# A change to a kernel

A Trainium2 kernel in raw Bass. Each change is traced through the code before it is run; then its result is given, and at the end why.

## The inputs

From the reference program:

~~~python
kernel_name = 'mk_decoder_preln_d1_seqx_r4_4e9f67'
~~~

The reference program's inputs, by name, type and shape:

~~~text
x: float32 [32, 256, 256]
ctx_1024: float32 [32, 256, 256]
fside_Bx16xSxS2_0: float32 [32, 16, 256, 256]
fside_SxS2_0: float32 [256, 256]
mask_BxS2_bf0: bool [32, 256]
L0_attn_Wq: float32 [1024, 256]
L0_attn_Wk: float32 [128, 256]
L0_attn_Wv: float32 [128, 256]
L0_attn_Wo: float32 [256, 1024]
L0_xattn_Wq: float32 [256, 256]
L0_xattn_bq: float32 [256]
L0_xattn_Wk: float32 [256, 256]
L0_xattn_bk: float32 [256]
L0_xattn_Wv: float32 [256, 256]
L0_xattn_bv: float32 [256]
L0_xattn_Wo: float32 [256, 256]
L0_xattn_bo: float32 [256]
L0_ffn_gate_w: float32 [8, 256]
L0_ffn_lb_bias: float32 [8]
L0_ffn_w1: float32 [8, 256, 256]
L0_ffn_w2: float32 [8, 256, 256]
L0_ffn_cfc: float32 [256, 256]
L0_ffn_cproj: float32 [256, 256]
~~~

## The kernel

This version passes the check below. Parts that the changes do not touch are left out, as marked.

~~~python
from contextlib import ExitStack
import concourse.bass as bass
from concourse import mybir
F32 = mybir.dt.float32
F16 = mybir.dt.float16
U32 = mybir.dt.uint32
U8 = mybir.dt.uint8
ALU = mybir.AluOpType
ACT = mybir.ActivationFunctionType
AX = mybir.AxisListType
P = 128
BATCHES, T, D = 32, 256, 256
CT = T // P
CD = D // P
AH, AD = 8, 128
BH, BD = 16, 16
NE = 8
# ... lines 18 to 23 stand in the diff
W_UP = 64.0
R_UP = 4.0
H_UP = R_UP * R_UP
MASKED = -3.0e38
# ... lines 28 to 37 stand in the diff
XO0 = WO0 + AH * D
W10 = XO0 + CD * D
W20 = W10 + NX * CD * HID
# ... lines 41 to 43 left out
NC = IO0 + NE
STAGE = 1024
# ... lines 46 to 48 left out
ORDERS = {name: order(text) for name, text in dict(
# ... lines 50 to 62 left out
    scalar="""
        c_sq:8@4 a_n:1@1 a_s:2@1 a_q:3@1 a_pt:1@1 a_n:2@1 b_o:0@3 a_s:3@1 a_pv:0@1 a_s:4@1 a_n:3@1 a_pt:2@1
        a_s:5@1 a_pv:1@1 a_n:4@1 a_s:6@1 c_ln:0@3 a_pt:3@1 a_n:5@1 c_T:0@3 b_s:0@2 a_pv:2@1 w_split:7@1 b_p:0@2
        a_pt:4@1 c_gate:0@3 b_v:0@2 c_f1:0@3 b_s:1@2 c_sq:0@3 b_p:1@2 c_f1:1@3 a_n:6@1 b_s:2@2 c_sq:1@3 b_p:2@2
# ... lines 67 to 89 stand in the diff
        b_pv:11@4 b_pv:12@4 b_kv:0@3 a_s:1@2 c_f2:7@5 b_pv:13@4 a_s:2@2 a_pt:0@2 a_q:3@2 a_s:3@2 b_pv:14@4
        b_pv:15@4 a_pt:1@2 a_pv:0@2 a_s:4@2 b_o:0@4 c_f2:8@5 a_s:5@2 b_wo:0@4 a_pt:2@2 a_s:6@2 a_pv:1@2 b_kv:1@3
        a_pt:3@2 b_s:0@3 c_T:0@4 b_s:1@3 a_pv:2@2 a_pt:4@2 c_gate:0@4 c_f1:0@4 a_s:7@2 b_s:2@3 c_f1:1@4 a_pv:3@2
# ... lines 93 to 97 left out
def after(batch, per_batch, n):
    if isinstance(batch, int):
# ... lines 100 to 106 stand in the diff
            return ctx.enter_context(nc.sbuf_tensor(name, shape, dt))
        def bank(name):
            return ctx.enter_context(nc.psum_tensor(name, [P, 512], F32))
        def sem(name):
            return ctx.enter_context(nc.semaphore(name))
        wh = sb("w_hi", [P, NW], F16)
        wl = sb("w_lo", [P, NW], F16)
        cst = sb("constants", [P, NC])
        ident = cst[:, ID0:ID0 + P]
        tri = cst[:, TRI0:TRI0 + 256]
# ... lines 117 to 119 left out
        half_mask = sb("half_mask", [P, CT * T])
        pad = sb("key_padding", [P, T // 4], U32)
        b_mask = sb("b_mask", [P, CT * T])
        bq = sb("bq", [P, CD])
        bq_half = sb("bq_half", [P, CD])
# ... lines 125 to 135 left out
        acc = sb("acc", [P, CT, D])
        ln = {}
        for st in "abc":
# ... lines 139 to 148 left out
        a_q = sb("a_qT", [P, 2, 2, T])
        a_qh = sb("a_qT_hi", [P, AH, T], F16)
        a_ql = sb("a_qT_lo", [P, AH, T], F16)
        a_t = sb("a_neg_scores", [P, 2, 384])
        a_p = sb("a_probs", [P, DEPTH, 384])
        a_pTh = sb("a_probsT_hi", [P, 2, 384], F16)
        a_pTl = sb("a_probsT_lo", [P, 2, 384], F16)
# ... lines 156 to 158 left out
        a_oh = sb("a_oT_hi", [P, AH, T], F16)
        a_ol = sb("a_oT_lo", [P, AH, T], F16)
# ... lines 161 to 166 left out
        b_q2 = sb("b_qT_hi_lo", [P, 2, CD, T], F16)
        q_stack = sb("q_stack", [P, PAIRS, T], F16)
# ... lines 169 to 183 stand in the diff
        c_r = sb("c_relu", [P, 2, 2 * T])
        c_h = sb("c_hidden", [P, 2 * T])
        c_hh = sb("c_hidden_hi", [P, 2, 2 * T], F16)
# ... lines 187 to 196 left out
        g_we = sb("g_weights", [P, CT, NE])
        ps_as, ps_apt, ps_am = bank("ps_a_scores"), bank("ps_a_probsT"), bank("ps_a_misc")
# ... lines 199 to 205 stand in the diff
        s_xln, s_xres, s_ctx = sem("x_ln_loaded"), sem("x_res_loaded"), sem("ctx_loaded")
        s_out = sem("out_stored")
# ... lines 208 to 216 left out
        s_xl = {st: sem(f"{st}_xT_lo_ready") for st in "abc"}
        a_kv_ps, a_kv_ok, a_vl_ok = sem("a_kv_in_psum"), sem("a_kv_ready"), sem("a_v_lo_ready")
        a_kh_ok, a_kl_ok = sem("a_k_hi_ready"), sem("a_k_lo_ready")
        a_q_ps, a_q_ok = sem("a_q_in_psum"), sem("a_q_ready")
        a_qh_ok, a_ql_ok = sem("a_q_hi_ready"), sem("a_q_lo_ready")
        a_s_ps, a_t_ok, a_e_ok = sem("a_scores_in_psum"), sem("a_neg_scores_ready"), sem("a_exp_ready")
        a_i_ok, a_n_ok = sem("a_inv_ready"), sem("a_probs_ready")
        a_pt_ps, a_pth_ok, a_pt_ok = sem("a_probsT_in_psum"), sem("a_probsT_hi_ready"), sem("a_probsT_ready")
        a_pv_ps, a_oh_ok, a_o_ok = sem("a_pv_in_psum"), sem("a_oT_hi_ready"), sem("a_oT_ready")
# ... lines 226 to 230 left out
        b_vh_ok, b_vl_ok = sem("b_v_hi_ready"), sem("b_v_lo_ready")
        b_k_dram, b_q_dram = sem("b_k_hi_lo_stored"), sem("b_q_hi_lo_stored")
# ... lines 233 to 239 stand in the diff
        b_oh_ok, b_o_ok = sem("b_oT_hi_ready"), sem("b_oT_ready")
        b_res_ok, b_wo_ps, x2_ok = sem("x1_bo_ready"), sem("b_wo_in_psum"), sem("x2_ready")
        c_g_ps, c_gd, c_ex = sem("c_logits_in_psum"), sem("c_gate_steps"), sem("c_gate_exp")
        c_f1_ps, c_r_ok, c_sq_ok = sem("c_hidden_in_psum"), sem("c_relu_ready"), sem("c_square_ready")
        c_hh_ok, c_h_ok = sem("c_hidden_hi_ready"), sem("c_hidden_ready")
# ... lines 245 to 253 stand in the diff
            return 16 * (n // SLOTS + 1)
# ... lines 255 to 261 left out
        def iterations(eng, engine, steps):
            for i in range(BATCHES + LAGS):
                walk(engine, steps, i)
# ... lines 265 to 283 stand in the diff
                    sp.wait_ge(s_lo, n - SLOTS + 1)
                    if n < N_PIECES:
                        a, z = pieces[n]
                        sp.dma_start(bias[:, slot, 0:z - a], wpair_d[:, a:z]).then_inc(s_stage[slot], 16)
                    else:
                        sp.dma_start(bias[:, slot, :], bias_d[n - N_PIECES]).then_inc(s_bias[slot], 16)
            def a_ln(b, _):
# ... lines 291 to 355 left out
            sp.wait_ge(s_out, 16 * BATCHES)
        @block.gpsimd
        def _(gp):
            gp.memset(minus_half[:, :], -0.5).then_inc(s_fix, 1)
            gp.memset(eps[:, :], EPS).then_inc(s_fix, 1)
# ... lines 361 to 370 stand in the diff
                    gp.wait_ge(s_var[st], after(b, 2, 2))
                    gp.tensor_tensor(L["ve"][:, :], L["mv"][:, :, 1], eps[:, :], ALU.add).then_inc(s_ve[st], 1)
                    gp.tensor_tensor(L["nmean"][:, :], zeros[:, 0:CT], L["mv"][:, :, 0],
                                     ALU.subtract).then_inc(s_ve[st], 1)
                    gp.wait_ge(s_ve[st], after(b, 2, 2))
                    gp.wait_ge(s_xn[st], after(b, 2, 0))
# ... lines 377 to 382 stand in the diff
                gp.wait_ge(a_s_ps, after(b, AH, 0))
                gp.tensor_tensor(a_kl[:, :], a_k[:, :], a_kh[:, :], ALU.subtract).then_inc(a_kl_ok, 1)
            def a_q_lo(b, r):
                gp.wait_ge(a_qh_ok, after(b, 4, r + 1))
                gp.wait_ge(a_s_ps, after(b, AH, 2 * r + 2 - AH))
# ... lines 388 to 402 left out
            def b_split_q(b, _):
# ... lines 404 to 406 left out
                gp.tensor_tensor(b_q2[:, 1, :, :], b_qf[:, :, :], b_q2[:, 0, :, :], ALU.subtract).then_inc(b_ql_ok, 1)
# ... lines 408 to 414 stand in the diff
                if j == 0:
                    gp.wait_ge(b_m_ok, after(b, 1, 1))
                if j % 2 == 0:
                    gp.wait_ge(s_bias[slot], after(b, 32, 16 * (p // SLOTS + 1)))
                part = bias[:, slot, (j % 2) * 512:(j % 2) * 512 + 512]
# ... lines 420 to 441 left out
        def _(act):
            def w_hi(n):
                a, z = pieces[n]
                act.wait_ge(s_stage[n % SLOTS], stage_count(n))
                act.activation(wh[:, a:z], bias[:, n % SLOTS, 0:z - a], ACT.Copy, scale=W_UP).then_inc(s_hi, 1)
# ... lines 447 to 456 stand in the diff
                    act.wait_ge(s_nmr[st], after(b, 1, 1))
                    act.wait_ge(s_lnT[st], after(b, 1, 0))
                    for c in range(CT):
                        act.activation(L["xn"][:, c, :], x[:, c, :], ACT.Identity, bias=L["nmr"][:, c:c + 1],
                                       scale=L["rstd"][:, c:c + 1]).then_inc(s_xn[st], 1)
                return step
            def ln_hi(st, free_sem, per_batch):
                def step(b, _):
                    L = ln[st]
                    act.wait_ge(s_lnT[st], after(b, 1, 1))
                    act.wait_ge(free_sem, after(b, per_batch, 0))
                    act.activation(L["hi"][:, :, :], ln_bank[st][:, :].rearrange("p (k t) -> p k t", k=CD),
# ... lines 469 to 474 stand in the diff
                act.wait_ge(a_pv_ps, after(b, AH, 0))
                act.activation(a_vh[:, :, :], ps_am[:, T:2 * T].rearrange("p (c d) -> p c d", c=CT), ACT.Copy,
                               scale=1.0 / W_UP).then_inc(a_kv_ok, 1)
                act.wait_ge(a_kv_ok, after(b, 2, 1))
                act.wait_ge(a_s_ps, after(b, AH, 0))
# ... lines 480 to 484 left out
            def a_s(b, h):
# ... lines 486 to 490 left out
                act.activation(a_p[:, d, 128:384], a_t[:, u, 128:384], ACT.Exp, bias=a_mx[:, u, 1:2], scale=-1.0,
                               accum_out=a_sum[:, d, 1:2]).then_inc(a_e_ok, 1)
            def a_n(b, h):
                u = h % DEPTH
                act.wait_ge(a_i_ok, after(b, AH, h + 1))
                act.activation(a_p[:, u, 0:128], a_p[:, u, 0:128], ACT.Copy, scale=a_inv[:, u, 0:1])
                act.activation(a_p[:, u, 128:384], a_p[:, u, 128:384], ACT.Copy,
                               scale=a_inv[:, u, 1:2]).then_inc(a_n_ok, 1)
# ... lines 499 to 509 stand in the diff
                for m in range(CD):
# ... lines 511 to 516 stand in the diff
                    act.activation(b_q2[:, 0, m, :], ps_c1[:, m * T:(m + 1) * T], ACT.Identity, bias=bq_half[:, m:m + 1],
                                   scale=B_HALF / W_UP).then_inc(b_qh_ok, 1)
# ... lines 519 to 541 stand in the diff
                act.wait_ge(b_wo_ps, after(b, 1, 0))
                act.activation(b_oh[:, :, :], ps_bm[:, :].rearrange("p (m t) -> p m t", m=CD),
                               ACT.Copy).then_inc(b_oh_ok, 1)
            def c_gate(b, _):
                act.wait_ge(c_gd, after(b, GATE_STEPS, 1))
                act.wait_ge(c_gd, after(b, GATE_STEPS, 0))
                act.activation(g_ex[:, :, :], g_lg[:, :, :], ACT.Exp, scale=-1.0).then_inc(c_ex, 1)
            def c_f1(b, e):
# ... lines 550 to 556 stand in the diff
                act.activation(c_hh[:, e % 2, :], c_r[:, e % 2, :], ACT.Square).then_inc(c_hh_ok, 1)
            iterations(act, "scalar", dict(w_split=w_split,
                                           a_T=ln_hi("a", a_q_ps, 4), b_T=ln_hi("b", b_q_ps, 1), c_T=ln_hi("c", c_f1_ps, NX),
                                 a_ln=ln_xn("a", x_ln), b_ln=ln_xn("b", x1), c_ln=ln_xn("c", x2),
                                 a_kv=a_kv, a_q=a_q_hi, a_s=a_s, a_n=a_n, a_pt=a_pt, a_pv=a_pv, b_kv=b_kv, b_q=b_q,
                                 b_v=b_v_hi, b_s=b_s, b_p=b_p_hi, b_o=b_o_hi, c_gate=c_gate, c_f1=c_f1, c_sq=c_sq))
        @block.vector
        def _(dve):
            def w_lo(n):
                dve.wait_ge(s_hi, n + 1)
                a, z = pieces[n]
                dve.scalar_tensor_tensor(out=wl[:, a:z], in0=bias[:, n % SLOTS, 0:z - a], scalar=W_UP,
                                         in1=wh[:, a:z], op0=ALU.mult, op1=ALU.subtract).then_inc(s_lo, 1)
# ... lines 570 to 580 stand in the diff
                    if part == 0:
# ... lines 582 to 591 left out
            def ln_lo(st):
                def step(b, _):
                    L = ln[st]
# ... lines 595 to 604 left out
            def a_kv(b, _):
                dve.wait_ge(a_kv_ok, after(b, 2, 2))
                dve.wait_ge(a_pv_ps, after(b, AH, 0))
                dve.scalar_tensor_tensor(out=a_vl[:, :, :], in0=ps_am[:, T:2 * T].rearrange("p (c d) -> p c d", c=CT),
                                         scalar=1.0 / W_UP, in1=a_vh[:, :, :], op0=ALU.mult,
                                         op1=ALU.subtract).then_inc(a_vl_ok, 1)
# ... lines 611 to 627 stand in the diff
                u = h % 2
# ... lines 629 to 637 stand in the diff
                u = h % DEPTH
                dve.wait_ge(a_e_ok, after(b, AH, h + 1))
                dve.reciprocal(a_inv[:, u, :], a_sum[:, u, :]).then_inc(a_i_ok, 1)
# ... lines 641 to 647 left out
            def b_k_copy(b, _):
                dve.wait_ge(b_kh_ok, after(b, 2, 2))
                dve.wait_ge(b_kl_ok, after(b, 1, 0))
                for m in range(CD):
                    dve.tensor_scalar(b_kf[:, m, :], ps_c1[:, m * T:(m + 1) * T], 1.0 / W_UP, bk[:, m:m + 1],
                                      ALU.mult, ALU.add).then_inc(b_kf_ok, 1)
            def b_q_copy(b, _):
                dve.wait_ge(b_qh_ok, after(b, 2, 2))
                dve.wait_ge(b_ql_ok, after(b, 1, 0))
                for m in range(CD):
# ... lines 658 to 663 stand in the diff
                    last = dve.scalar_tensor_tensor(out=b_mask[:, c * T:(c + 1) * T], in0=pad[:, :].bitcast(U8),
# ... lines 665 to 667 left out
            def b_s(b, j):
                u = j % 2
                slot = (j // 2) % SLOTS
                dve.wait_ge(b_s_ps, after(b, BH, j + 1))
                dve.wait_ge(b_c_ok, after(b, BH, j + 1))
                dve.wait_ge(b_e_ok, after(b, BH, j - 1))
# ... lines 674 to 698 stand in the diff
                dve.wait_ge(b_wo_ps, after(b, 1, 0))
                dve.tensor_tensor(b_ol[:, :, :], ps_bm[:, :].rearrange("p (m t) -> p m t", m=CD),
                                  b_oh[:, :, :], ALU.subtract).then_inc(b_o_ok, 1)
            def b_wo(b, _):
# ... lines 703 to 708 left out
            def c_gate(b, part):
# ... lines 710 to 761 left out
                else:
# ... lines 763 to 766 left out
                    last.then_inc(c_gd, 1)
            def c_f2(b, e):
# ... lines 769 to 775 stand in the diff
                dve.wait_ge(c_a_ok, after(b, NX, e))
# ... lines 777 to 783 stand in the diff
            iterations(dve, "vector", dict(w_split=w_split,
# ... lines 785 to 797 stand in the diff
            def pair_product(out, stat, mov, full=False, chunks=CD):
                parts = [("h", "h"), ("h", "l"), ("l", "h")] + ([("l", "l")] if full else [])
                for k in range(chunks):
                    for n, (s, m) in enumerate(parts):
                        last = pe.matmul(out, stat(s, k), mov(m, k), start=(k == 0 and n == 0),
                                         stop=(k == chunks - 1 and n == len(parts) - 1))
                return last
            def w(part, at, width):
                return (wh if part == "h" else wl)[:, at:at + width]
            def tokens(st):
                L = ln[st]
# ... lines 809 to 811 left out
            def ln_T(st):
                def step(b, _):
                    L = ln[st]
# ... lines 815 to 822 left out
                    for k in range(CD):
                        for c in range(CT):
                            last = pe.transpose(ln_bank[st][:, k * T + c * P:k * T + (c + 1) * P],
                                                L["xn"][:, c, k * P:(k + 1) * P], ident)
                    last.then_inc(s_lnT[st], 1)
# ... lines 828 to 833 stand in the diff
                    last = pair_product(ps_am[:, T + c * AD:T + (c + 1) * AD], lambda s, k: ta(s, k, c * P, P),
# ... lines 835 to 875 stand in the diff
                pe.wait_ge(a_o_ok, after(b, AH, AH))
# ... lines 877 to 903 left out
            def b_s(b, j):
# ... lines 905 to 932 stand in the diff
                last.then_inc(b_oT_ps, 1)
            def b_wo(b, _):
# ... lines 935 to 949 left out
            def c_f1(b, e):
                weights(b, W10 + (e + 1) * CD * HID)
# ... lines 952 to 971 stand in the diff
                last.then_inc(c_f2_ps, 1)
            iterations(pe, "tensor", dict(a_T=ln_T("a"), b_T=ln_T("b"), c_T=ln_T("c"),
                                a_kv=a_kv, a_q=a_qp, a_s=a_s, a_pt=a_pt, a_pv=a_pv, a_wo=a_wo, b_kv=b_kv, b_q=b_q,
                                b_s=b_s, b_pv=b_pv, b_o=b_o_T, b_wo=b_wo, c_gate=c_gate, c_f1=c_f1,
                                c_f2=c_f2))
def constants():
    import numpy as np
    cst = np.zeros((P, NC), np.float32)
# ... lines 980 to 991 left out
def kernel(**inputs):
# ... lines 993 to 996 left out
    def chunks(m):
# ... lines 998 to 1004 stand in the diff
    wpair += [chunks(a["L0_ffn_cproj"].T)] + [chunks(a["L0_ffn_w2"][e].T) for e in range(NE)]
    wpair += [chunks(a["L0_ffn_gate_w"].T)]
    cst = constants()
# ... lines 1008 to 1034 left out
~~~

## The check

Each version is built for the chip and then run in the instruction-level simulator with its race detector on. The run must end, and the outputs must be finite and agree with the reference within bounds. A version can fail by a data race, a semaphore race, a deadlock, NaN or inf, wrong values, a read of memory that it has not written, or a refusal by the build. The simulator fills memory that was never written with NaN and refuses most reads of bytes that still belong to an earlier tile.

## Change 1, to the kernel above

~~~diff
--- before.py
+++ after.py
@@ -18,6 +18,8 @@
 NX = NE + 1
 HID = 256
 PAIRS = BH // 2
+VW = 2 * BD + 1
+GROUPS = [(0, 6), (6, 11), (11, 16)]
 DEPTH = 4
 RING = 4
 SLOTS = 4
@@ -28,10 +30,10 @@
 EPS = 1e-5
 A_SCALE = 1.0 / float(AD) ** 0.5
 B_HALF = 0.5 / float(BD) ** 0.5
-WQ0 = 0
-WK0 = WQ0 + CD * AH * AD
+WK0 = 0
 WV0 = WK0 + CD * AD
-XQ0 = WV0 + CD * AD
+WQ0 = WV0 + CD * AD
+XQ0 = WQ0 + CD * AH * AD
 XK0 = XQ0 + CD * D
 XV0 = XK0 + CD * D
 WO0 = XV0 + CD * D
@@ -67,23 +69,21 @@
         c_f1:2@3 a_pv:3@1 a_pt:5@1 b_s:3@2 c_sq:2@3 b_p:3@2 c_f1:3@3 a_s:7@1 b_s:4@2 a_pv:4@1 b_p:4@2
         w_split:8@1 c_f1:4@3 c_sq:3@3 b_s:5@2 b_p:5@2 c_f1:5@3 a_pt:6@1 b_s:6@2 a_pv:5@1 b_p:6@2 a_n:7@1
         c_sq:4@3 b_s:7@2 c_f1:6@3 w_split:9@1 b_p:7@2 a_pv:6@1 a_pt:7@1 b_s:8@2 b_p:8@2 a_pv:7@1 w_split:10@1
-        a_ln:0@0 c_sq:5@3 b_s:9@2 b_p:9@2 c_f1:7@3 b_s:10@2 w_split:11@1 b_p:10@2 c_sq:6@3 b_s:11@2 w_split:12@1
-        b_p:11@2 a_T:0@0 w_split:13@1 c_f1:8@3 w_split:14@1 b_s:12@2 w_split:15@1 b_p:12@2 w_split:3@0 a_kv:0@0
+        w_split:0@0 w_split:1@0 a_ln:0@0 w_split:2@0 c_sq:5@3 b_s:9@2 b_p:9@2 c_f1:7@3 b_s:10@2 w_split:11@1 b_p:10@2 c_sq:6@3 b_s:11@2 w_split:12@1
+        b_p:11@2 a_T:0@0 w_split:3@0 w_split:13@1 c_f1:8@3 w_split:14@1 b_s:12@2 w_split:15@1 b_p:12@2 a_kv:0@0
         b_ln:0@1 b_s:13@2 b_p:13@2 w_split:4@0 b_T:0@1 a_q:0@0 w_split:5@0 c_sq:7@3 b_s:14@2 w_split:6@0
         b_p:14@2 b_q:0@1 a_q:1@0 b_s:15@2 b_p:15@2 a_s:0@0 b_kv:0@1 a_n:0@0 a_s:1@0 a_q:2@0 a_pt:0@0""",
-    vector="""
-        w_split:3@2 b_k:0@3 c_f2:7@5 a_s:2@2 a_r:1@2 a_pt:0@2 a_q:3@2 a_s:3@2 b_n:0@4 a_r:2@2 w_split:4@2
+    vector=""" b_k:0@3 c_f2:7@5 a_s:2@2 a_r:1@2 a_pt:0@2 a_q:3@2 a_s:3@2 b_n:2@4 a_r:2@2 w_split:4@2
         a_s:4@2 a_pt:1@2 b_o:0@4 c_f2:8@5 a_r:3@2 a_s:5@2 a_pv:0@2 w_split:5@2 b_wo:0@4 c_ln:0@4 a_r:4@2
         c_ln:1@4 a_s:6@2 a_pt:2@2 a_ln:0@1 b_kv:0@3 a_r:5@2 a_pv:1@2 b_s:0@3 a_pt:3@2 a_r:6@2 c_T:0@4 b_s:1@3
         c_gate:0@4 c_gate:1@4 w_split:6@2 a_pv:2@2 c_gate:2@4 b_p:0@3 c_gate:3@4 c_gate:4@4 a_pt:4@2 c_gate:5@4
         b_s:2@3 c_gate:6@4 c_gate:7@4 b_p:1@3 c_gate:8@4 c_gate:9@4 c_gate:10@4 c_gate:11@4 c_gate:12@4 b_s:3@3
-        b_p:2@3 c_f2:0@4 b_s:4@3 a_s:7@2 a_pv:3@2 a_ln:1@1 b_p:3@3 c_f2:1@4 b_s:5@3 a_pt:5@2 b_p:4@3 a_r:7@2
+        b_p:2@3 c_f2:0@4 b_s:4@3 a_s:7@2 a_pv:3@2 a_ln:1@1 w_split:0@1 w_split:1@1 b_p:3@3 c_f2:1@4 b_s:5@3 a_pt:5@2 b_p:4@3 a_r:7@2
         c_f2:2@4 b_s:6@3 a_pv:4@2 w_split:7@2 b_p:5@3 b_s:7@3 a_pt:6@2 a_pv:5@2 b_p:6@3 b_s:8@3 w_split:8@2
-        c_f2:3@4 b_s:9@3 b_p:7@3 a_pv:6@2 a_pt:7@2 b_s:10@3 w_split:9@2 a_pv:7@2 w_split:10@2 b_p:8@3
-        w_split:11@2 b_p:9@3 c_f2:4@4 w_split:12@2 b_s:11@3 b_p:10@3 a_wo:0@2 b_s:12@3 b_ln:0@2 b_p:11@3 a_T:0@1
+        c_f2:3@4 b_s:9@3 b_p:7@3 a_pv:6@2 a_pt:7@2 b_s:10@3 b_n:0@3 w_split:9@2 a_pv:7@2 w_split:10@2 b_p:8@3
+        w_split:11@2 b_p:9@3 c_f2:4@4 w_split:12@2 b_s:11@3 b_p:10@3 a_wo:0@2 b_s:12@3 b_ln:0@2 b_p:11@3 a_T:0@1 w_split:2@1 w_split:3@1
         b_ln:1@2 b_s:13@3 c_f2:5@4 b_p:12@3 w_split:13@2 a_kv:0@1 b_s:14@3 b_mask:0@2 a_q:0@1 b_p:13@3 b_T:0@2
-        c_f2:6@4 a_q:1@1 b_s:15@3 w_split:14@2 b_p:14@3 b_q:0@2 a_s:0@1 a_q:2@1 w_split:15@2 b_p:15@3 a_r:0@1
-        b_r:0@3 a_s:1@1""",
+        c_f2:6@4 a_q:1@1 b_s:15@3 b_n:1@3 w_split:14@2 b_p:14@3 b_q:0@2 a_s:0@1 a_q:2@1 w_split:15@2 b_p:15@3 a_r:0@1 a_s:1@1""",
     tensor="""
         a_pv:7@3 c_f2:4@5 b_s:11@4 a_wo:0@3 b_s:12@4 c_f1:8@5 a_T:0@2 b_pv:7@4 b_s:13@4 c_f2:5@5 a_kv:0@2
         b_s:14@4 b_pv:8@4 c_f2:6@5 a_q:0@2 b_T:0@3 b_pv:9@4 b_pv:10@4 b_s:15@4 a_q:1@2 b_q:0@3 a_s:0@2 a_q:2@2
@@ -100,7 +100,6 @@
         return max(batch * per_batch + n, 0)
     return batch * per_batch + n
 N_PIECES = (NW + STAGE - 1) // STAGE
-A_PIECES = -(-XQ0 // STAGE)
 def build(nc, x_d, ctx_d, bias_d, mask_d, pad_d, wpair_d, cst_d, bq_d, bk_d, bv_d, bo_d, lb_d, stk_d, out_d):
     with ExitStack() as ctx:
         def sb(name, shape, dt=F32):
@@ -169,15 +168,14 @@
         k_even = sb("k_stack_even", [P, PAIRS, T], F16)
         k_odd = sb("k_stack_odd", [P, PAIRS, T], F16)
         b_vf = sb("b_v", [P, CT, D])
-        b_vh = sb("b_v_hi", [P, CT, D], F16)
-        b_vl = sb("b_v_lo", [P, CT, D], F16)
+        b_v3 = sb("b_v_lo_hi_one", [P, CT, BH, VW + 1], F16)
         bias = sb("bias", [P, SLOTS, 2 * CT * T])
         b_t = sb("b_neg_scores", [P, 2, CT, T])
         b_p2 = sb("b_probs_hi_lo", [P, DEPTH, CT, 2, T], F16)
         b_pT = sb("b_probsT_hi_lo", [P, RING, CT, 2, CT, P], F16)
         b_mx = sb("b_neg_max", [P, 2, CT])
-        b_sum = sb("b_sum", [P, CT, BH])
         b_inv = sb("b_inv", [P, CT, BH])
+        b_a = sb("b_out_sum", [P, CT, 6, BD])
         b_o = sb("b_out", [P, CT, D])
         b_oh = sb("b_oT_hi", [P, CD, T], F16)
         b_ol = sb("b_oT_lo", [P, CD, T], F16)
@@ -199,7 +197,7 @@
         ps_bs, ps_bp, ps_bm = bank("ps_b_scores"), bank("ps_b_probs"), bank("ps_b_misc")
         ps_c1, ps_c2 = bank("ps_c_hidden"), bank("ps_c_out")
         ln_bank = {"a": ps_am, "b": ps_c1, "c": ps_c1}
-        s_cst = sem("consts_loaded")
+        s_tab, s_cst = sem("tables_loaded"), sem("consts_loaded")
         s_stage = [sem(f"stage_loaded{n}") for n in range(SLOTS)]
         s_hi, s_lo, s_fix = sem("w_hi_ready"), sem("w_lo_ready"), sem("pool_setup_ready")
         s_bias = [sem(f"bias_loaded{n}") for n in range(SLOTS)]
@@ -233,7 +231,7 @@
         b_kst_ok, b_qst_ok = sem("b_k_stack_loaded"), sem("b_q_stack_loaded")
         b_c_ok = sem("b_bias_mask_ready")
         b_s_ps, b_t_ok, b_e_ok = sem("b_scores_in_psum"), sem("b_neg_scores_ready"), sem("b_exp_ready")
-        b_i_ok = sem("b_inv_ready")
+        b_i_ok, b_ab_ok = sem("b_inv_ready"), sem("b_out_sum_ready")
         b_ph_ok, b_p_ok = sem("b_probs_hi_ready"), sem("b_probs_hi_lo_ready")
         b_pT_ok = [sem(f"b_probsT_loaded{n}") for n in range(RING)]
         b_pv_ps, b_of_ok, b_oT_ps = sem("b_pv_in_psum"), sem("b_out_ready"), sem("b_oT_in_psum")
@@ -245,9 +243,30 @@
         c_f2_ps, c_a_ok = sem("c_out_in_psum"), sem("c_acc_ready")
         s_carry = sem("carrier")
         GATE_STEPS = 18
+        def first(b):
+            return isinstance(b, int) and b == 0
+        def final(b):
+            return isinstance(b, int) and b == BATCHES - 1
+        def a_q_bank(b, r):
+            return ps_c1 if first(b) and r % 2 == 0 else ps_am
+        def a_s_bank(b, h):
+            return ps_bs if first(b) and h % 2 else ps_as
+        def a_pt_bank(b, h):
+            return ps_bp if first(b) and h % 2 else ps_apt
+        def a_pv_bank(b, h):
+            return (ps_c2 if h % 2 else ps_bm) if first(b) else ps_am
+        def b_s_bank(b, j):
+            return ps_as if final(b) and j % 2 else ps_bs
+        def b_p_bank(b, j):
+            return ps_apt if final(b) and j % 2 else ps_bp
+        def c_f1_bank(b, e):
+            return ps_am if final(b) and e % 2 else ps_c1
+        def c_f2_bank(b, e):
+            return ps_bs if final(b) and e % 2 == 0 else ps_c2
         pieces = [(n * STAGE, min(NW, (n + 1) * STAGE)) for n in range(N_PIECES)]
-        N_CONST = 7
-        FIX = 7
+        N_CONST = 6
+        CLEARED = 6
+        FIX = CLEARED + 2
         def carry_waits(eng):
             eng.sem_inc(s_carry, 1)
         def stage_count(n):
@@ -265,19 +284,19 @@
         block = ctx.enter_context(nc.Block())
         @block.sync
         def _(sp):
-            sp.dma_start(cst[:, :], cst_d).then_inc(s_cst, 16)
             sp.dma_start(x_ln[:, :, :], x_d[0]).then_inc(s_xln, 16)
+            sp.dma_start(cst[:, :], cst_d).then_inc(s_tab, 16)
+            for n in range(SLOTS):
+                a, z = pieces[n]
+                sp.dma_start(bias[:, n, 0:z - a], wpair_d[:, a:z]).then_inc(s_stage[n], 16)
+            sp.dma_start(half_mask[:, :], mask_d).then_inc(s_cst, 16)
             sp.dma_start(bq[:, :], bq_d).then_inc(s_cst, 16)
             sp.dma_start(bk[:, :], bk_d).then_inc(s_cst, 16)
             sp.dma_start(bv[:, :], bv_d).then_inc(s_cst, 16)
             sp.dma_start(bo[:, :], bo_d).then_inc(s_cst, 16)
             sp.dma_start(lb[:, :], lb_d).then_inc(s_cst, 16)
-            sp.dma_start(half_mask[:, :], mask_d).then_inc(s_cst, 16)
             sp.dma_start(ctx_f[:, :, :], ctx_d[0]).then_inc(s_ctx, 16)
             sp.dma_start(pad[:, :], pad_d[0]).then_inc(s_pad, 16)
-            for n in range(SLOTS):
-                a, z = pieces[n]
-                sp.dma_start(bias[:, n, 0:z - a], wpair_d[:, a:z]).then_inc(s_stage[n], 16)
             def w_load(b, n):
                 if isinstance(b, int) and b == 0:
                     slot = n % SLOTS
@@ -361,10 +380,12 @@
             gp.memset(zeros[:, :], 0.0).then_inc(s_fix, 1)
             gp.memset(k_even[:, :, :], 0.0).then_inc(s_fix, 1)
             gp.memset(k_odd[:, :, :], 0.0).then_inc(s_fix, 1)
-            gp.wait_ge(s_cst, 16 * N_CONST)
-            gp.tensor_scalar(half_mask[:, :], half_mask[:, :], 0.5, None, ALU.mult).then_inc(s_fix, 1)
-            gp.tensor_scalar(bq_half[:, :], bq[:, :], B_HALF, None, ALU.mult).then_inc(s_fix, 1)
-            gp.wait_ge(s_fix, FIX)
+            gp.memset(b_v3[:, :, :, 2 * BD:VW], 1.0).then_inc(s_fix, 1)
+            gp.wait_ge(s_fix, CLEARED)
+            def halves():
+                gp.wait_ge(s_cst, 16 * N_CONST)
+                gp.tensor_scalar(half_mask[:, :], half_mask[:, :], 0.5, None, ALU.mult).then_inc(s_fix, 1)
+                gp.tensor_scalar(bq_half[:, :], bq[:, :], B_HALF, None, ALU.mult).then_inc(s_fix, 1)
             def ln_rstd(st):
                 def step(b, _):
                     L = ln[st]
@@ -377,6 +398,8 @@
                     gp.tensor_tensor(L["rstd"][:, :], L["ve"][:, :], minus_half[:, :], ALU.pow).then_inc(s_rstd[st], 1)
                     gp.wait_ge(s_rstd[st], after(b, 1, 1))
                     gp.tensor_tensor(L["nmr"][:, :], L["nmean"][:, :], L["rstd"][:, :], ALU.mult).then_inc(s_nmr[st], 1)
+                    if st == "a" and isinstance(b, int) and b == 0:
+                        halves()
                 return step
             def a_kv(b, _):
                 gp.wait_ge(a_kh_ok, after(b, 1, 1))
@@ -408,7 +431,10 @@
             def b_v_lo(b, _):
                 gp.wait_ge(b_vh_ok, after(b, 1, 1))
                 gp.wait_ge(b_pv_ps, after(b, BH, 0))
-                gp.tensor_tensor(b_vl[:, :, :], b_vf[:, :, :], b_vh[:, :, :], ALU.subtract).then_inc(b_vl_ok, 1)
+                for c in range(CT):
+                    last = gp.tensor_tensor(b_v3[:, c, :, 0:BD], b_vf[:, c, :].rearrange("p (h d) -> p h d", d=BD),
+                                            b_v3[:, c, :, BD:2 * BD], ALU.subtract)
+                last.then_inc(b_vl_ok, 1)
             def b_comb(b, j):
                 p = j // 2
                 slot = p % SLOTS
@@ -447,10 +473,6 @@
             def w_split(b, n):
                 if isinstance(b, int) and b == 0:
                     w_hi(n)
-            for n in range(A_PIECES):
-                w_hi(n)
-            act.wait_ge(s_cst, 16 * N_CONST)
-            act.wait_ge(s_fix, FIX)
             def ln_xn(st, x):
                 def step(b, _):
                     L = ln[st]
@@ -469,6 +491,8 @@
                                    ACT.Copy).then_inc(s_xh[st], 1)
                 return step
             def a_kv(b, _):
+                if isinstance(b, int) and b == 0:
+                    act.wait_ge(s_tab, 16)
                 act.wait_ge(a_kv_ps, after(b, 1, 1))
                 act.wait_ge(a_kl_ok, after(b, 1, 0))
                 act.activation(a_k[:, :], ps_am[:, 0:T], ACT.Identity, bias=pe_first, scale=1.0 / W_UP).then_inc(a_kv_ok, 1)
@@ -499,11 +523,11 @@
             def a_pt(b, h):
                 act.wait_ge(a_pt_ps, after(b, AH, h + 1))
                 act.wait_ge(a_pv_ps, after(b, AH, h - 1))
-                act.activation(a_pTh[:, h % 2, :], ps_apt[:, 0:384], ACT.Copy).then_inc(a_pth_ok, 1)
+                act.activation(a_pTh[:, h % 2, :], a_pt_bank(b, h)[:, 0:384], ACT.Copy).then_inc(a_pth_ok, 1)
             def a_pv(b, h):
                 act.wait_ge(a_pv_ps, after(b, AH, h + 1))
                 act.wait_ge(a_wo_ps, after(b, 1, 0))
-                act.activation(a_oh[:, h, :], ps_am[:, 0:T], ACT.Copy).then_inc(a_oh_ok, 1)
+                act.activation(a_oh[:, h, :], a_pv_bank(b, h)[:, 0:T], ACT.Copy).then_inc(a_oh_ok, 1)
             def b_kv(b, _):
                 act.wait_ge(b_k_ps, after(b, 1, 1))
                 act.wait_ge(b_k_dram, after(b, 64, 0))
@@ -511,6 +535,9 @@
                     act.activation(b_k2[:, 0, m, :], ps_c1[:, m * T:(m + 1) * T], ACT.Identity, bias=bk[:, m:m + 1],
                                    scale=1.0 / W_UP).then_inc(b_kh_ok, 1)
             def b_q(b, _):
+                if isinstance(b, int) and b == 0:
+                    act.wait_ge(s_cst, 16 * N_CONST)
+                    act.wait_ge(s_fix, FIX)
                 act.wait_ge(b_q_ps, after(b, 1, 1))
                 act.wait_ge(b_q_dram, after(b, 64, 0))
                 for m in range(CD):
@@ -519,23 +546,25 @@
             def b_v_hi(b, _):
                 act.wait_ge(b_vf_ok, after(b, 1, 1))
                 act.wait_ge(b_pv_ps, after(b, BH, 0))
-                act.activation(b_vh[:, :, :], b_vf[:, :, :], ACT.Copy).then_inc(b_vh_ok, 1)
+                for c in range(CT):
+                    last = act.activation(b_v3[:, c, :, BD:2 * BD], b_vf[:, c, :].rearrange("p (h d) -> p h d", d=BD),
+                                          ACT.Copy)
+                last.then_inc(b_vh_ok, 1)
             def b_s(b, j):
                 u = j % 2
                 act.wait_ge(b_t_ok, after(b, BH, j + 1))
-                act.wait_ge(b_p_ok, after(b, BH, j))
-                if j == 0:
-                    act.wait_ge(b_i_ok, after(b, 1, 0))
-                act.activation(ps_bp[:, 0:T], b_t[:, u, 0, :], ACT.Exp, bias=b_mx[:, u, 0:1], scale=-1.0,
-                               accum_out=b_sum[:, 0, j:j + 1])
-                act.activation(ps_bp[:, T:2 * T], b_t[:, u, 1, :], ACT.Exp, bias=b_mx[:, u, 1:2], scale=-1.0,
-                               accum_out=b_sum[:, 1, j:j + 1]).then_inc(b_e_ok, 1)
+                if final(b) and j == 1:
+                    act.wait_ge(a_pt_ok, BATCHES * AH)
+                act.wait_ge(b_p_ok, after(b, BH, max(j - 1, 0) if final(b) else j))
+                bank_p = b_p_bank(b, j)
+                act.activation(bank_p[:, 0:T], b_t[:, u, 0, :], ACT.Exp, bias=b_mx[:, u, 0:1], scale=-1.0)
+                act.activation(bank_p[:, T:2 * T], b_t[:, u, 1, :], ACT.Exp, bias=b_mx[:, u, 1:2], scale=-1.0).then_inc(b_e_ok, 1)
             def b_p_hi(b, j):
                 act.wait_ge(b_e_ok, after(b, BH, j + 1))
                 free = b * BH + j - DEPTH
                 if free >= 0:
                     act.wait_ge(b_pT_ok[free % RING], 16 * (free // RING + 1))
-                act.activation(b_p2[:, j % DEPTH, :, 0, :], ps_bp[:, :].rearrange("p (c t) -> p c t", c=CT),
+                act.activation(b_p2[:, j % DEPTH, :, 0, :], b_p_bank(b, j)[:, :].rearrange("p (c t) -> p c t", c=CT),
                                ACT.Copy).then_inc(b_ph_ok, 1)
             def b_o_hi(b, _):
                 act.wait_ge(b_oT_ps, after(b, 1, 1))
@@ -550,7 +579,7 @@
                 act.wait_ge(c_f1_ps, after(b, NX, e + 1))
                 act.wait_ge(c_sq_ok, after(b, NX, e - 1))
                 act.wait_ge(c_hh_ok, after(b, NX, e - 1))
-                act.activation(c_r[:, e % 2, :], ps_c1[:, :], ACT.Relu, scale=R_UP / W_UP).then_inc(c_r_ok, 1)
+                act.activation(c_r[:, e % 2, :], c_f1_bank(b, e)[:, :], ACT.Relu, scale=R_UP / W_UP).then_inc(c_r_ok, 1)
             def c_sq(b, e):
                 act.wait_ge(c_r_ok, after(b, NX, e + 1))
                 act.wait_ge(c_f2_ps, after(b, NX, e - 1))
@@ -570,11 +599,6 @@
             def w_split(b, n):
                 if isinstance(b, int) and b == 0:
                     w_lo(n)
-            for n in range(A_PIECES):
-                w_lo(n)
-            dve.wait_ge(s_lo, A_PIECES)
-            dve.wait_ge(s_cst, 16 * N_CONST)
-            dve.wait_ge(s_fix, FIX)
             def ln_parts(st, x, x_ok, x_count):
                 def step(b, part):
                     L = ln[st]
@@ -611,17 +635,19 @@
             def a_pt(b, h):
                 dve.wait_ge(a_pth_ok, after(b, AH, h + 1))
                 dve.wait_ge(a_pv_ps, after(b, AH, h - 1))
-                dve.tensor_tensor(a_pTl[:, h % 2, :], ps_apt[:, 0:384], a_pTh[:, h % 2, :],
+                dve.tensor_tensor(a_pTl[:, h % 2, :], a_pt_bank(b, h)[:, 0:384], a_pTh[:, h % 2, :],
                                   ALU.subtract).then_inc(a_pt_ok, 1)
             def a_pv(b, h):
                 dve.wait_ge(a_oh_ok, after(b, AH, h + 1))
                 dve.wait_ge(a_wo_ps, after(b, 1, 0))
-                dve.tensor_tensor(a_ol[:, h, :], ps_am[:, 0:T], a_oh[:, h, :], ALU.subtract).then_inc(a_o_ok, 1)
+                dve.tensor_tensor(a_ol[:, h, :], a_pv_bank(b, h)[:, 0:T], a_oh[:, h, :], ALU.subtract).then_inc(a_o_ok, 1)
             def a_qp(b, r):
+                if isinstance(b, int) and b == 0 and r == 0:
+                    dve.wait_ge(s_tab, 16)
                 dve.wait_ge(a_q_ps, after(b, 4, r + 1))
                 dve.wait_ge(a_ql_ok, after(b, 4, r - 1))
                 for n in range(2):
-                    last = dve.scalar_tensor_tensor(out=a_q[:, r % 2, n, :], in0=ps_am[:, n * T:(n + 1) * T],
+                    last = dve.scalar_tensor_tensor(out=a_q[:, r % 2, n, :], in0=a_q_bank(b, r)[:, n * T:(n + 1) * T],
                                                     scalar=1.0 / W_UP, in1=pe_t, op0=ALU.mult, op1=ALU.add)
                 last.then_inc(a_q_ok, 1)
             def a_s(b, h):
@@ -629,9 +655,9 @@
                 dve.wait_ge(a_s_ps, after(b, AH, h + 1))
                 dve.wait_ge(a_e_ok, after(b, AH, h - 1))
                 carry_waits(dve)
-                dve.tensor_tensor_reduce(out=a_t[:, u, 0:128], in0=ps_as[:, 0:128], in1=tri[:, 128:256], scale=-A_SCALE,
+                dve.tensor_tensor_reduce(out=a_t[:, u, 0:128], in0=a_s_bank(b, h)[:, 0:128], in1=tri[:, 128:256], scale=-A_SCALE,
                                          scalar=3.0e38, op0=ALU.add, op1=ALU.min, accum_out=a_mx[:, u, 0:1])
-                dve.tensor_tensor_reduce(out=a_t[:, u, 128:384], in0=ps_as[:, 128:384], in1=tri, scale=-A_SCALE,
+                dve.tensor_tensor_reduce(out=a_t[:, u, 128:384], in0=a_s_bank(b, h)[:, 128:384], in1=tri, scale=-A_SCALE,
                                          scalar=3.0e38, op0=ALU.add, op1=ALU.min,
                                          accum_out=a_mx[:, u, 1:2]).then_inc(a_t_ok, 1)
             def a_r(b, h):
@@ -658,6 +684,9 @@
                     dve.tensor_scalar(b_qf[:, m, :], ps_c1[:, m * T:(m + 1) * T], B_HALF / W_UP, bq_half[:, m:m + 1],
                                       ALU.mult, ALU.add).then_inc(b_qf_ok, 1)
             def b_mask_row(b, _):
+                if isinstance(b, int) and b == 0:
+                    dve.wait_ge(s_cst, 16 * N_CONST)
+                    dve.wait_ge(s_fix, FIX)
                 dve.wait_ge(s_pad, after(b, 16, 16))
                 dve.wait_ge(b_c_ok, after(b, BH, 0))
                 for c in range(CT):
@@ -674,25 +703,30 @@
                 carry_waits(dve)
                 for c in range(CT):
                     at = (j % 2) * 512 + c * T
-                    last = dve.tensor_tensor_reduce(out=b_t[:, u, c, :], in0=ps_bs[:, c * T:(c + 1) * T],
+                    last = dve.tensor_tensor_reduce(out=b_t[:, u, c, :], in0=b_s_bank(b, j)[:, c * T:(c + 1) * T],
                                                     in1=bias[:, slot, at:at + T], scale=-2.0, scalar=3.0e38,
                                                     op0=ALU.add, op1=ALU.min, accum_out=b_mx[:, u, c:c + 1])
                 last.then_inc(b_t_ok, 1)
             def b_p_lo(b, j):
                 dve.wait_ge(b_ph_ok, after(b, BH, j + 1))
-                dve.tensor_tensor(b_p2[:, j % DEPTH, :, 1, :], ps_bp[:, :].rearrange("p (c t) -> p c t", c=CT),
+                dve.tensor_tensor(b_p2[:, j % DEPTH, :, 1, :], b_p_bank(b, j)[:, :].rearrange("p (c t) -> p c t", c=CT),
                                   b_p2[:, j % DEPTH, :, 0, :], ALU.subtract).then_inc(b_p_ok, 1)
-            def b_r(b, _):
-                dve.wait_ge(b_e_ok, after(b, BH, BH))
-                dve.wait_ge(b_of_ok, after(b, 1, 0))
-                dve.reciprocal(b_inv[:, :, :], b_sum[:, :, :]).then_inc(b_i_ok, 1)
-            def b_n(b, _):
-                dve.wait_ge(b_pv_ps, after(b, BH, BH))
-                dve.wait_ge(b_i_ok, after(b, 1, 1))
+            def b_n(b, g):
+                at, to = GROUPS[g]
+                part = ps_bm[:, :].rearrange("p (c t) -> p c t", c=CT)[:, :, 0:(to - at) * VW].rearrange(
+                    "p c (h w) -> p c h w", w=VW)
+                b_o4 = b_o[:, :, at * BD:to * BD].rearrange("p c (h d) -> p c h d", d=BD)
+                dve.wait_ge(b_pv_ps, after(b, BH, to))
                 dve.wait_ge(b_oT_ps, after(b, 1, 0))
-                dve.tensor_tensor(b_o[:, :, :].rearrange("p c (h d) -> p (c h) d", d=BD),
-                                  ps_bm[:, :].rearrange("p (g d) -> p g d", d=BD),
-                                  b_inv[:, :, :].rearrange("p c h -> p (c h)").unsqueeze(2).to_broadcast([P, CT * BH, BD]),
+                carry_waits(dve)
+                dve.reciprocal(b_inv[:, :, at:to], part[:, :, :, 2 * BD]).then_inc(b_i_ok, 1)
+                dve.tensor_copy(b_a[:, :, 0:to - at, :], part[:, :, :, 0:BD]).then_inc(b_i_ok, 1)
+                dve.wait_ge(b_i_ok, after(b, 6, 2 * g + 2))
+                dve.tensor_tensor(b_a[:, :, 0:to - at, :], part[:, :, :, BD:2 * BD], b_a[:, :, 0:to - at, :],
+                                  ALU.add).then_inc(b_ab_ok, 1)
+                dve.wait_ge(b_ab_ok, after(b, 3, g + 1))
+                dve.tensor_tensor(b_o4, b_a[:, :, 0:to - at, :],
+                                  b_inv[:, :, at:to].unsqueeze(3).to_broadcast([P, CT, to - at, BD]),
                                   ALU.mult).then_inc(b_of_ok, 1)
             def b_o_lo(b, _):
                 dve.wait_ge(b_oh_ok, after(b, 1, 1))
@@ -769,7 +803,7 @@
                 dve.wait_ge(c_f2_ps, after(b, NX, e + 1))
                 if e == 0:
                     dve.wait_ge(s_out, after(b, 16, 0))
-                    dve.scalar_tensor_tensor(out=acc[:, :, :], in0=ps_c2[:, :].rearrange("p (c d) -> p c d", c=CT),
+                    dve.scalar_tensor_tensor(out=acc[:, :, :], in0=c_f2_bank(b, e)[:, :].rearrange("p (c d) -> p c d", c=CT),
                                              scalar=1.0 / (W_UP * H_UP), in1=x2[:, :, :], op0=ALU.mult,
                                              op1=ALU.add).then_inc(c_a_ok, 1)
                     return
@@ -777,7 +811,7 @@
                 if e == 1:
                     dve.wait_ge(c_gd, after(b, GATE_STEPS, GATE_STEPS))
                 for c in range(CT):
-                    last = dve.scalar_tensor_tensor(out=acc[:, c, :], in0=ps_c2[:, c * D:(c + 1) * D],
+                    last = dve.scalar_tensor_tensor(out=acc[:, c, :], in0=c_f2_bank(b, e)[:, c * D:(c + 1) * D],
                                                     scalar=g_we[:, c, e - 1:e], in1=acc[:, c, :],
                                                     op0=ALU.mult, op1=ALU.add)
                 last.then_inc(c_a_ok, 1)
@@ -785,13 +819,11 @@
                                            a_ln=ln_parts("a", x_ln, s_xln, 16), b_ln=ln_parts("b", x1, x1_ok, 1),
                                  c_ln=ln_parts("c", x2, x2_ok, 1), a_T=ln_lo("a"), b_T=ln_lo("b"), c_T=ln_lo("c"),
                                  a_wo=a_wo, a_kv=a_kv, a_pt=a_pt, a_pv=a_pv, a_q=a_qp, a_s=a_s, b_kv=b_kv, b_k=b_k_copy, b_q=b_q_copy, b_mask=b_mask_row,
-                                 b_s=b_s, b_p=b_p_lo, b_n=b_n, a_r=a_r, b_r=b_r, b_o=b_o_lo, b_wo=b_wo,
+                                 b_s=b_s, b_p=b_p_lo, b_n=b_n, a_r=a_r, b_o=b_o_lo, b_wo=b_wo,
                                  c_gate=c_gate, c_f2=c_f2))
         @block.tensor
         def _(pe):
-            pe.wait_ge(s_lo, A_PIECES)
-            pe.wait_ge(s_cst, 16 * N_CONST)
-            pe.wait_ge(s_fix, FIX)
+            pe.wait_ge(s_tab, 16)
             def weights(b, end):
                 if isinstance(b, int) and b == 0:
                     pe.wait_ge(s_lo, (end + STAGE - 1) // STAGE)
@@ -828,6 +860,7 @@
                 return step
             ta, tb, tc = tokens("a"), tokens("b"), tokens("c")
             def a_kv(b, _):
+                weights(b, WQ0)
                 pe.wait_ge(s_xl["a"], after(b, 1, 1))
                 pair_product(ps_am[:, 0:T], lambda s, k: w(s, WK0 + k * AD, AD), lambda m, k: ta(m, k))
                 for c in range(CT):
@@ -835,41 +868,54 @@
                                         lambda m, k: w(m, WV0 + k * AD, AD))
                 last.then_inc(a_kv_ps, 1)
             def a_qp(b, r):
-                if r == 0:
+                weights(b, WQ0 + (AH + 2 * r + 2) * AD)
+                if first(b):
+                    if r == 0:
+                        pe.wait_ge(s_xl["a"], 1)
+                    elif r == 1:
+                        pe.wait_ge(a_vl_ok, 1)
+                    else:
+                        pe.wait_ge(a_q_ok, r - 1)
+                elif r == 0:
                     pe.wait_ge(a_vl_ok, after(b, 1, 1))
                 else:
                     pe.wait_ge(a_q_ok, after(b, 4, r))
                 for n in range(2):
                     h = 2 * r + n
-                    last = pair_product(ps_am[:, n * T:(n + 1) * T],
+                    last = pair_product(a_q_bank(b, r)[:, n * T:(n + 1) * T],
                                         lambda s, k: w(s, WQ0 + k * AH * AD + h * AD, AD), lambda m, k: ta(m, k))
                 last.then_inc(a_q_ps, 1)
             def a_s(b, h):
                 if h == 0:
                     pe.wait_ge(a_kl_ok, after(b, 1, 1))
                 pe.wait_ge(a_ql_ok, after(b, 4, h // 2 + 1))
-                pe.wait_ge(a_t_ok, after(b, AH, h))
-                for out, q0, keys in [(ps_as[:, 0:128], 0, P), (ps_as[:, 128:384], P, T)]:
+                pe.wait_ge(a_t_ok, max(h - 1, 0) if first(b) else after(b, AH, h))
+                bank_s = a_s_bank(b, h)
+                for out, q0, keys in [(bank_s[:, 0:128], 0, P), (bank_s[:, 128:384], P, T)]:
                     for n, (q, k) in enumerate([(a_qh, a_kh), (a_qh, a_kl), (a_ql, a_kh)]):
                         last = pe.matmul(out, q[:, h, q0:q0 + P], k[:, 0:keys], start=(n == 0), stop=(n == 2))
                 last.then_inc(a_s_ps, 1)
             def a_pt(b, h):
                 u = h % DEPTH
                 pe.wait_ge(a_n_ok, after(b, AH, h + 1))
-                pe.wait_ge(a_pt_ok, after(b, AH, h))
-                pe.transpose(ps_apt[:, 0:128], a_p[:, u, 0:128], ident)
-                pe.transpose(ps_apt[:, 128:256], a_p[:, u, 128:256], ident)
-                pe.transpose(ps_apt[:, 256:384], a_p[:, u, 256:384], ident).then_inc(a_pt_ps, 1)
+                pe.wait_ge(a_pt_ok, max(h - 1, 0) if first(b) else after(b, AH, h))
+                bank_t = a_pt_bank(b, h)
+                pe.transpose(bank_t[:, 0:128], a_p[:, u, 0:128], ident)
+                pe.transpose(bank_t[:, 128:256], a_p[:, u, 128:256], ident)
+                pe.transpose(bank_t[:, 256:384], a_p[:, u, 256:384], ident).then_inc(a_pt_ps, 1)
             def a_pv(b, h):
                 u = h % 2
                 pe.wait_ge(a_pt_ok, after(b, AH, h + 1))
-                if h == 0:
+                bank_v = a_pv_bank(b, h)
+                if first(b):
+                    pe.wait_ge(a_o_ok, max(h - 1, 0))
+                elif h == 0:
                     pe.wait_ge(a_q_ok, after(b, 4, 4))
                 else:
                     pe.wait_ge(a_o_ok, after(b, AH, h))
                 for n, (v, pT) in enumerate([(a_vh, a_pTh), (a_vh, a_pTl), (a_vl, a_pTh)]):
-                    pe.matmul(ps_am[:, 0:T], v[:, 0, :], pT[:, u, 0:T], start=(n == 0), stop=False)
-                    last = pe.matmul(ps_am[:, P:T], v[:, 1, :], pT[:, u, T:384], start=False, stop=(n == 2))
+                    pe.matmul(bank_v[:, 0:T], v[:, 0, :], pT[:, u, 0:T], start=(n == 0), stop=False)
+                    last = pe.matmul(bank_v[:, P:T], v[:, 1, :], pT[:, u, T:384], start=False, stop=(n == 2))
                 last.then_inc(a_pv_ps, 1)
             def a_wo(b, _):
                 weights(b, XO0)
@@ -905,28 +951,32 @@
                 if j == 0:
                     pe.wait_ge(b_qst_ok, after(b, 16, 16))
                     pe.wait_ge(b_kst_ok, after(b, 32, 32))
-                pe.wait_ge(b_t_ok, after(b, BH, j))
+                if final(b) and j == 1:
+                    pe.wait_ge(a_t_ok, BATCHES * AH)
+                pe.wait_ge(b_t_ok, after(b, BH, max(j - 1, 0) if final(b) else j))
+                bank_s = b_s_bank(b, j)
                 k = k_even if j % 2 == 0 else k_odd
                 for c in range(CT):
-                    last = pe.matmul(ps_bs[:, c * T:(c + 1) * T], q_stack[:, j // 2, c * P:(c + 1) * P], k[:, j // 2, :],
+                    last = pe.matmul(bank_s[:, c * T:(c + 1) * T], q_stack[:, j // 2, c * P:(c + 1) * P], k[:, j // 2, :],
                                      start=True, stop=True)
                 last.then_inc(b_s_ps, 1)
             def b_pv(b, j):
                 u = (b * BH + j) % RING
                 pe.wait_ge(b_pT_ok[u], 16 * ((b * BH + j) // RING + 1))
+                g = [n for n, (at, to) in enumerate(GROUPS) if at <= j < to][0]
                 if j == 0:
                     pe.wait_ge(x2_ok, after(b, 1, 0))
                     pe.wait_ge(b_vl_ok, after(b, 1, 1))
-                for c in range(CT):
-                    at = c * D + j * BD
-                    for s in range(CT):
-                        for n, (part, v) in enumerate([(0, b_vh), (0, b_vl), (1, b_vh)]):
-                            last = pe.matmul(ps_bm[:, at:at + BD], b_pT[:, u, c, part, s, :],
-                                             v[:, s, j * BD:(j + 1) * BD], start=(s == 0 and n == 0),
-                                             stop=(s == CT - 1 and n == 2))
+                elif j == GROUPS[g][0]:
+                    pe.wait_ge(b_of_ok, after(b, 3, g))
+                for c in range(CT):
+                    at = c * T + (j - GROUPS[g][0]) * VW
+                    for n, (part, v0, s) in enumerate([(0, 0, 0), (1, BD, 0), (1, BD, 1), (0, 0, 1)]):
+                        last = pe.matmul(ps_bm[:, at + v0:at + VW], b_pT[:, u, c, part, s, :], b_v3[:, s, j, v0:VW],
+                                         start=(n == 0), stop=(n == 3))
                 last.then_inc(b_pv_ps, 1)
             def b_o_T(b, _):
-                pe.wait_ge(b_of_ok, after(b, 1, 1))
+                pe.wait_ge(b_of_ok, after(b, 3, 3))
                 for m in range(CD):
                     for c in range(CT):
                         last = pe.transpose(ps_bm[:, m * T + c * P:m * T + (c + 1) * P], b_o[:, c, m * P:(m + 1) * P], ident)
@@ -952,20 +1002,25 @@
                 if e == 0:
                     pe.wait_ge(s_xl["c"], after(b, 1, 1))
                 else:
-                    pe.wait_ge(c_r_ok, after(b, NX, e))
+                    pe.wait_ge(c_r_ok, after(b, NX, e - 1 if final(b) else e))
                 for m in range(2):
-                    last = pair_product(ps_c1[:, m * T:(m + 1) * T],
+                    last = pair_product(c_f1_bank(b, e)[:, m * T:(m + 1) * T],
                                         lambda s, k: w(s, W10 + (e * CD + k) * HID + m * P, P), lambda mm, k: tc(mm, k))
                 last.then_inc(c_f1_ps, 1)
             def c_f2(b, e):
                 weights(b, W20 + (e + 1) * 2 * D)
                 pe.wait_ge(c_h_ok, after(b, NX, e + 1))
-                if e == 0:
+                if final(b):
+                    if e == 1:
+                        pe.wait_ge(c_gd, BATCHES * GATE_STEPS)
+                    elif e > 1:
+                        pe.wait_ge(c_a_ok, after(b, NX, e - 1))
+                elif e == 0:
                     pe.wait_ge(c_gd, after(b, GATE_STEPS, GATE_STEPS))
                 else:
                     pe.wait_ge(c_a_ok, after(b, NX, e))
                 for c in range(CT):
-                    last = pair_product(ps_c2[:, c * D:(c + 1) * D],
+                    last = pair_product(c_f2_bank(b, e)[:, c * D:(c + 1) * D],
                                         lambda s, m: (c_hh if s == "h" else c_hl)[:, e % 2,
                                                                                   m * T + c * P:m * T + (c + 1) * P],
                                         lambda mm, m: w(mm, W20 + (e * 2 + m) * D, D))
@@ -998,7 +1053,7 @@
         return m.reshape(-1, P, m.shape[1]).transpose(1, 0, 2).reshape(P, -1)
     rows_of = np.array([[(2 * (2 * g + m) + h) * BD + d for h in range(2) for d in range(BD) for g in range(PAIRS // CD)]
                         for m in range(CD)]).reshape(D)
-    wpair = [chunks(a["L0_attn_Wq"].T), chunks(a["L0_attn_Wk"].T), chunks(a["L0_attn_Wv"].T),
+    wpair = [chunks(a["L0_attn_Wk"].T), chunks(a["L0_attn_Wv"].T), chunks(a["L0_attn_Wq"].T),
              chunks(a["L0_xattn_Wq"].T[:, rows_of]), chunks(a["L0_xattn_Wk"].T[:, rows_of]), chunks(a["L0_xattn_Wv"].T),
              chunks(a["L0_attn_Wo"].T), chunks(a["L0_xattn_Wo"].T), chunks(a["L0_ffn_cfc"].T)]
     wpair += [chunks(a["L0_ffn_w1"][e].T) for e in range(NE)]
~~~

### Trace

1. The diff in order.
- New `VW = 33` and `GROUPS` (0,6), (6,11), (11,16). The weight layout becomes K, V, Q.
- Orders: `w_split:0..3` enter the walks, `b_n` becomes three parts, and `b_r` goes.
- Buffers: `b_v3` replaces `b_vh` and `b_vl`, `b_a` is new, `b_sum` goes. Semaphores `s_tab` and `b_ab_ok` are added.
- Bank selectors apply to batch 0 and batch 31. `N_CONST` is 6, `CLEARED` 6, `FIX` 8.
- sp load order changes. gp gets a memset of ones and `halves()`. Start-up waits on ACT, DVE and PE move into steps.
- `b_n`, `b_pv`, `b_o_T`, `c_f1`, `c_f2`, `a_*` and the host order of `wpair` are edited.

2. Layout. `WK0=0`, `WV0=256`, `WQ0=512`, `XQ0=2560`; the host list puts Wk, Wv, Wq in the same order. `a_qp` head 2r+1, chunk 1 ends at 512+(8+2r+2)*128: 1792, 2048, 2304, 2560 for r=0..3, needing 2, 2, 3, 3 pieces. `a_kv` ends at 512, one piece. The `weights` calls give exactly those counts.

3. Weight pieces. ACT walks 0, 1, `a_ln`, 2, `a_T`, 3, 4, 5, 6 at lag 0, then 7 onward at lag 1. DVE walks 0, 1, 2, 3 at lag 1, then 4 onward at lag 2. Each piece occurs once, in order, so `s_hi >= n+1` and `s_lo` counts keep their meaning. Could the splits block the LayerNorm? DVE does `a_ln:0@1` and `a_ln:1@1` before `w_split:0@1`; ACT splits 0 and 1 wait only for preloaded slots. sp's piece 4 needs `s_lo >= 1`, which DVE reaches without it. No cycle.

4. Constants. `s_tab` gets one DMA, and waits are for 16. `s_cst` gets six DMAs (half_mask, bq, bk, bv, bo, lb), and every wait is for 96, the full total. PE waits `s_tab` before `ident`, ACT before `pe_first`, DVE before `pe_t` and later `tri`. `s_fix` has six memsets and two halvings, eight in all.

5. Does an engine read a late constant without the moved wait? ACT's `b_q:0@1` precedes `b_kv:0@1`, so `bk` and `bq_half` are covered. DVE's `b_mask:0@2` precedes `b_q:0@2`; `b_k:0@3` and `b_kv:0@3` come an iteration later. gp runs `halves()` in its first LayerNorm step, before its B work. DVE's `a_wo:0@2` stands before `b_mask:0@2`, and its body is left out; nothing printed shows it using a constant. The printed reads close.

6. Clears. `k_even`, `k_odd` and the ones column are set before `gp.wait_ge(s_fix, CLEARED)`. Every later gp increment, including `b_vl_ok` and the K low half, carries that order to its waiters. PE waits `b_vl_ok` at j=0, so columns 0:16 (gp), 16:32 (ACT, through `b_vh_ok`) and 32 (memset) are all written. Column 33 is never read.

7. `b_pv`. Head j writes `c*256 + idx*33`; the widest group ends at 198 below 256. The four matmuls are hi x [lo, hi, 1] for s=0 with start, lo x [hi, 1] for both s, then hi x [lo, hi, 1] for s=1. Does start spoil a neighbour? The Trainium skill's PSUM page says `first_mm` clears bits over the bank, not data. Each chain finishes before the next one starts, so no open sum is hurt. Lo columns sum hi·v_lo, middle columns (hi+lo)·v_hi, and column 32 the row sum. `b_n` adds the first two and multiplies by the reciprocal of the third: the intended quotient.

8. Group handover. `b_n` 0 waits `16b+6`, raises `b_i_ok` twice and waits `6b+2`, then `b_ab_ok` `3b+1`, then `b_of_ok`. PE at j=6 waits `3b+1`, at j=11 `3b+2`; `b_o_T` waits `3b+3`. So PE never writes `ps_bm` under a DVE read. `b_a` is rewritten only after `b_pv_ps` of the next group, which follows the previous product. In the next batch the first head waits `x2_ok`, so that reuse is ordered too.

9. Can the new `b_n` places deadlock? DVE's `b_n:0@3` stands after `b_p:7@3`. It needs `b_pv` of head 5, which needs probability 5. On PE, heads 5 and 6 lie ahead of `a_pv:7@3`, since the printed stretch from there opens with head 7. `b_n:1@3` needs head 10. PE has `b_pv:10@4` before `a_q:1@2`, and DVE's `b_p:10@3` is earlier. `b_pv:11@4` comes after and is released by `b_n:1`. `b_p:14` needs ring load 10, hence head 6, already past. `b_n:2@4` precedes `b_o:0@4`. No cycle.

10. Batch 0 banks. `a_q` goes c1, am, c1, am: besides its weight pieces, r=0 waits only `s_xl`, r=1 waits `a_vl_ok` (K and V drained), r=2 `a_q_ok >= 1`, r=3 `>= 2`. `a_s` h=2 waits `a_t_ok >= 1`, h=7 waits 6; `a_pt` is alike. `a_pv` h=2 waits `a_o_ok >= 1`. Can B touch the borrowed banks early? PE's `b_T:0@3` needs x1 of batch 0, behind every `a_o_ok`, and `b_kv` follows it in the queue. Closed. Batch 1 waits for 8, covering both banks.

11. Batch 31. `b_s` j=1 waits all 256 `a_t_ok` before `ps_as`, and ACT waits all 256 `a_pt_ok` before `ps_apt`; j=2 waits one drained result. `c_f1` e=1 enters `ps_am`, whose readers precede x1; e=2 waits one `c_r_ok`. `c_f2` e=0 enters `ps_bs`, drained before x2; e=1 enters `ps_c2` after all gate steps; e=2 waits one `c_a_ok`. Selectors match on writer and reader everywhere.

12. Operands. `b_n` patterns have three free dimensions at most, such as (2, 6, 16) with steps 256, 33, 1; the Trainium skill gives tensor_tensor 3-D patterns. Each takes one PSUM tensor input. gp touches only SBUF. SBUF grows by 128+768-128 bytes, too little to sum.

13. The riskiest new access is PE restarting `ps_bm` at heads 6 and 11, closed by `pe.wait_ge(b_of_ok, after(b, 3, g))`. What remains is left-out text: `a_wo` on DVE and bank waits in `ln_T`. The forecast is a pass.

Verdict before the run: it passes the check (chance of passing: 85 in 100).

### Result

The version passed the check.

## Why change 1 passed

A near version failed with a data race:

~~~text
RaceCondition: Single-core race (core 0)
READ(bias) without proper synchronization with prior op WRITE(bias) that updates stage_loaded3 to 32, but this READ only waited on stage_loaded3 >= 16. The prior op is SDMA packets on HWDGE queue of SP (qSPDynamicHW) engines 0,1,2,3,4,5,6,7,8,9,10,11,12,13,14,15 (#18 on engine 0).
Prior Instruction I-75 :  SP DMACopy wait:S[w_lo_ready]>=4 out=[dt.float32@bias_set+3072:[[4096, 128], [1, 1024]]] in=[dt.float32@in_wpair_set+7168:[[15888, 128], [1, 1024]]] queue=qSPDynamicHW mode=Copy oob_is_err=True cce_op=AluOpType.bypass single_packet=False ant_dge_precooked=True  update:S[stage_loaded3]+=16
[cut]
~~~

From that version to this one:

~~~diff
--- before.py
+++ after.py
@@ -74,6 +74,5 @@
         b_ln:0@1 b_s:13@2 b_p:13@2 w_split:4@0 b_T:0@1 a_q:0@0 w_split:5@0 c_sq:7@3 b_s:14@2 w_split:6@0
         b_p:14@2 b_q:0@1 a_q:1@0 b_s:15@2 b_p:15@2 a_s:0@0 b_kv:0@1 a_n:0@0 a_s:1@0 a_q:2@0 a_pt:0@0""",
-    vector="""
-        w_split:3@2 b_k:0@3 c_f2:7@5 a_s:2@2 a_r:1@2 a_pt:0@2 a_q:3@2 a_s:3@2 b_n:2@4 a_r:2@2 w_split:4@2
+    vector=""" b_k:0@3 c_f2:7@5 a_s:2@2 a_r:1@2 a_pt:0@2 a_q:3@2 a_s:3@2 b_n:2@4 a_r:2@2 w_split:4@2
         a_s:4@2 a_pt:1@2 b_o:0@4 c_f2:8@5 a_r:3@2 a_s:5@2 a_pv:0@2 w_split:5@2 b_wo:0@4 c_ln:0@4 a_r:4@2
         c_ln:1@4 a_s:6@2 a_pt:2@2 a_ln:0@1 b_kv:0@3 a_r:5@2 a_pv:1@2 b_s:0@3 a_pt:3@2 a_r:6@2 c_T:0@4 b_s:1@3
~~~

The easiest place to break is the staging ring. The pieces `w_split` 0 to 3 now stand inside the walks, while sp refills a slot once `sp.wait_ge(s_lo, n - SLOTS + 1)` is met. That wait is sound only if DVE runs `w_lo` once per piece, in order.

The vector walk now has 0, 1, 2, 3 at lag 1 and 4 onward at lag 2. Its head, `vector=""" b_k:0@3`, no longer carries `w_split:3@2`.

The near version kept that entry beside `w_split:3@1`. Batch 0 piece 3 therefore ran in iteration 1 and again in iteration 2. The first run raised `w_lo_ready` to 4, which released the DMA of piece 7: `w_lo_ready]>=4`, source offset 7168 (7 x 1024), destination 3072 (slot 3). The second run waits only `dve.wait_ge(s_hi, n + 1)`, which carries no more than `stage_loaded3 >= 16`, while the refill raises that semaphore to 32. The printed part of the message does not name the reading instruction; it is likely the repeated `w_lo(3)`.

The deciding rule comes from the code (the slot is released on the `s_lo` count) and from the message. The restarts of `ps_bm` at heads 6 and 11 hold by a printed wait, `pe.wait_ge(b_of_ok, after(b, 3, g))`.

The trace in hindsight. The forecast was right. Step 3 decided it: "Each piece occurs once, in order" is exactly what the near version breaks, though step 13 ranked `ps_bm` as the riskiest access.

Step 1, "`w_split:0..3` enter the walks", is false: piece 3 already stood there (ACT `3@0`, DVE `3@2`). Only 0 to 2 enter; 3 moves. Its "Start-up waits on ACT, DVE and PE move into steps" is false in part for PE: only the weight wait moves into steps, the `s_cst` and `s_fix` waits go, and `pe.wait_ge(s_tab, 16)` stands at start-up.

Step 12, "Each takes one PSUM tensor input", is false for the last product of `b_n`: `b_a` and `b_inv` give it none.

Steps 5, 9 and 13 leaned on left-out lines: `a_wo`, the gpsimd walk, the end of the tensor walk and the waits in `ln_T`. The simulator pass settles these for the checker; chip behaviour is not run.

To carry over. When start-up work on a ring of slots moves into per-engine order lists, check that each piece appears exactly once per engine over all lags, because a repeated entry on the engine whose count releases slots (here DVE, through `s_lo`) can both reread a refilled slot and add to that count.
